# A change to a kernel

A Trainium2 kernel in raw Bass. Each change is traced through the code before it is run; then its result is given, and at the end why.

## The inputs

From the reference program:

~~~python
kernel_name = 'mk_decoder_postln_d1_seqx_r4_7a6ce6'
~~~

The reference program's inputs, by name, type and shape:

~~~text
x: float32 [4, 512, 256]
ctx_1024: float32 [4, 512, 256]
L0_attn_Wq: float32 [256, 256]
L0_attn_bq: float32 [256]
L0_attn_Wk: float32 [256, 256]
L0_attn_bk: float32 [256]
L0_attn_Wv: float32 [256, 256]
L0_attn_bv: float32 [256]
L0_attn_Wo: float32 [256, 256]
L0_attn_bo: float32 [256]
L0_xattn_Wq: float32 [256, 256]
L0_xattn_bq: float32 [256]
L0_xattn_Wk: float32 [256, 256]
L0_xattn_bk: float32 [256]
L0_xattn_Wv: float32 [256, 256]
L0_xattn_bv: float32 [256]
L0_xattn_Wo: float32 [256, 256]
L0_xattn_bo: float32 [256]
L0_ffn_gate_w: float32 [256, 8]
L0_ffn_gate_b: float32 [8]
L0_ffn_w1: float32 [8, 256, 1024]
L0_ffn_b1: float32 [8, 1024]
L0_ffn_w2: float32 [8, 1024, 256]
L0_ffn_b2: float32 [8, 256]
L0_ffn_ws1: float32 [256, 1024]
L0_ffn_bs1: float32 [1024]
L0_ffn_ws2: float32 [1024, 256]
L0_ffn_bs2: float32 [256]
~~~

## The kernel

This version passes the check below. Parts that the changes do not touch are left out, as marked.

~~~python
from contextlib import ExitStack
import concourse.bass as bass
from concourse import mybir
F = mybir.dt.float32
FR = mybir.dt.float32r
I32 = mybir.dt.int32
# ... lines 7 to 12 stand in the diff
NT = S // P
KD = D // P
E, HID = 8, 1024
NH = HID // P
HEADS, DH = 16, 16
HALF = HEADS // 2
PT_BANK = (0, 1, 4, 5)
QK_BANK = (6, 4, 7, 5)
UNITS = 16
SCALE1 = 1.0 / 16.0
# ... lines 23 to 26 left out
LOOPS = (TILES - 4) // 2
REST = 2 + 2 * LOOPS
SLOTS = TILES * P
CT = 2 * P
CHUNKS = T // CT
EARLY = 4
WARM = 24
WARM_B = 16
WARM_G = 5
WARM_E = 20
# ... lines 37 to 44 stand in the diff
          w1_d, b1T_d, w2_d, b2_d, ws1_d, bs1T_d, ws2_d, bs2_d, out_d):
    ctx = ExitStack()
    with ctx:
        def sb(name, shape, dt=F, stack=ctx):
            return stack.enter_context(nc.sbuf_tensor(name, shape, dt))
        def sem(name):
# ... lines 51 to 57 stand in the diff
        zero = sb("zero", [P, 1, 1])
        causal = sb("causal", [P, P])
        brow = sb("brow", [P, 3, D])
        bcol = sb("bcol", [P, 5, KD])
        logits = sb("logits", [P, B * NT, E])
        half_pow = sb("half_pow", [P, NT])
        stats = sb("stats", [P, NT, 6])
        mv = sb("mv", [P, 2, NT, 2])
        rstd = sb("rstd", [P, 2, NT])
        var_eps = sb("var_eps", [P, 2, NT])
# ... lines 68 to 70 left out
        pad_end = sb("pad_end", [P, TILES, 2])
        att = ExitStack()
        W_s = [sb("w1_s", [P, 4, 2, KD, D], FR, att)]
        q_stack = sb("q_stack", [P, HEADS, S], FR, att)
        W_s.append(sb("w2_s", [P, 4, 2, KD, D], FR, att))
        k_stack = sb("k_stack", [P, HEADS // 2, S], FR, att)
        a_s = sb("a_s", [P, 2, KD, S], FR, att)
        c_s = sb("c_s", [P, 2, KD, S], FR, att)
        q_s = sb("q_s", [P, KD, 2, S], FR, att)
        k_s = sb("k_s", [P, KD, 2, S], FR, att)
# ... lines 81 to 86 stand in the diff
        c_raw = sb("c_raw", [P, KD, S], F, att)
        v_wait = c_raw[:, :, :].rearrange("p k t -> p (k t)").rearrange("p (n d) -> p n d", n=NT)
        res = sb("res", [P, 2, NT, D], F, att)
        v_aug = sb("v_aug", [P, NT, HEADS, 32], F, att)
        pT = sb("pT", [P, 2, 2, 768], F, att)
        probs = pT[:, :, :, :].rearrange("p a b c -> p (a b c)")[:, 0:NT * S].rearrange(
            "p (n k) -> p n k", n=NT)
        pT_flat = pT[:, :, :, :].rearrange("p a b c -> p (a b c)")
        x2T = pT_flat[:, 0:KD * S].rearrange("p (k t) -> p k t", k=KD)
        lgT = pT_flat[:, KD * S:KD * S + P]
        raw2 = v_aug[:, :, :, :].rearrange("p a b c -> p (a b c)").rearrange(
            "p (w k n) -> p w k n", w=4, k=KD)
        attn = sb("attn", [P, NT, D], F, att)
        mx = sb("mx", [P, NT, HALF, 3], F, att)
        ncross = sb("ncross", [P, NT, HALF], F, att)
        dloc = sb("dloc", [P, 2, NT, HALF], F, att)
        wloc = sb("wloc", [P, NT, HALF], F, att)
        cw = sb("cw", [P, 4, NT, HALF], F, att)
        cmb = sb("cmb", [P, NT, HALF, DH], F, att)
        nmax = sb("nmax", [P, NT], F, att)
        den = sb("den", [P, 2, NT], F, att)
        turned = ExitStack()
        oT = sb("oT", [P, 2, 2, S], F, turned)
# ... lines 110 to 112 left out
        q1_s = sb("q1_s", [P, 2, KD, S], FR, att)
        att.close()
# ... lines 115 to 159 left out
        sb("kept", [P, EW], F, fin)
        yl = sb("yl", [P, B, NT, 2, D], F, fin)
        stats_f = sb("stats_f", [P, B, NT, 6], F, fin)
        mean_f = sb("mean_f", [P, B, NT, 2], F, fin)
        var_f, rstd_f, bias_f = (sb(n, [P, B, NT], F, fin) for n in ("var_f", "rstd_f", "bias_f"))
        fo = sb("fo", [P, B, NT, D], F, fin)
        fin.close()
        ps = ctx.enter_context(nc.psum_tensor("ps", [P, 8, 512], F))
        names = """x_in w1_in w2_in w1_hi w1_lo wvo_ps bvo_ps bvo bq_set b_in x_raw_in c_raw_in wsplit wsplit_hi consts consts2 masks xbo pad_set pad_out
          xa_hi xa_lo qk1_ps qk1_hi qk1_lo v1_ps v1_hi v1_lo s1_ps s1_max s1_exp p1_den
# ... lines 170 to 175 stand in the diff
          ws_hi ws1_lo ws2_lo sx_out sxT_ps sxT_out sx_hi sx_lo sh_ps sh_out sh_hi sh_lo sy_ps sy_out x_sum
          xT_ps xT_out meta_in h_ps h_out hT_ps hT_out y_ps y_sum y_out y_idx
          f_x f_x0 f_step f_var f_pow f_bias f_out o_sent
          """.split()
# ... lines 180 to 187 stand in the diff
            for n, (a, b) in enumerate(PARTS):
                m = nc.tensor.matmul(out, lhs(a), rhs(b), start=first and n == 0,
                                     stop=last and n == 2, skip_group_check=check)
            return m
        @block.sync
        def _(sp):
            for i in range(4):
                sp.dma_start(raw1[:, i, :, :], w_d[i].rearrange("(k p) n -> p k n", p=P)).then_inc(s["w1_in"], 16)
            sp.dma_start(x_raw[:, :, :], xT_d[:, 0:S].rearrange("(k p) t -> p k t", p=P)).then_inc(s["x_raw_in"], 16)
            sp.dma_start(bcol[:, :, :].rearrange("p i k -> p (i k)"), bcol_d).then_inc(s["b_in"], 16)
            sp.dma_start(brow[:, :, :], brow_d.partition_broadcast(P)).then_inc(s["b_in"], 16)
            sp.dma_start(gate_w[:, :, :], gate_w_d.rearrange("(k p) e -> p k e", p=P)).then_inc(s["b_in"], 16)
            sp.dma_start(gate_b[:, :], gate_b_d.rearrange("(p o) -> p o", o=1)).then_inc(s["b_in"], 16)
            for i in range(4):
                sp.dma_start(raw2[:, i, :, :], w_d[4 + i].rearrange("(k p) n -> p k n", p=P)).then_inc(s["w2_in"], 16)
            for b in range(B):
                sp.dma_start(X[:, NT * b:NT * b + NT, :],
                             x_d[b * S:(b + 1) * S, :].rearrange("(n p) d -> p n d", p=P)).then_inc(s["x_in"], 16)
            sp.dma_start(c_raw[:, :, :], cT_d[:, 0:S].rearrange("(k p) t -> p k t", p=P)).then_inc(s["c_raw_in"], 16)
            sp.wait_ge(s["pad_set"], 4)
# ... lines 208 to 233 stand in the diff
                             augT[:, :].bitcast(F)).then_inc(s["aug_in"], 16)
            def body(b, first, last):
                nb = (b + 1) % B
                if first:
                    sp.wait_ge(s["masks"], 1)
# ... lines 239 to 253 stand in the diff
                                 ws2_d.rearrange("(k p) n -> p k n", p=P)).then_inc(s["ws_in"], 16)
                aug_rows(b, 0)
# ... lines 256 to 272 stand in the diff
            body(B - 1, False, True)
            sp.wait_ge(s["lgT_out"], B)
            sp.wait_ge(s["x_kept"], 2 * B)
            sp.wait_ge(s["pad_out"], 32)
            sp.dma_start(b1T[:, 0:NH], bs1T_d).then_inc(s["eb_in"], 16)
            sp.dma_start(b1T[:, NH:], b1T_d).then_inc(s["eb_in"], 16)
            sp.dma_start(b2b[:, 0, :], bs2_d.partition_broadcast(P)).then_inc(s["eb_in"], 16)
            sp.dma_start(b2b[:, 1:, :], b2_d.partition_broadcast(P)).then_inc(s["eb_in"], 16)
            def load_expert(e):
# ... lines 282 to 311 left out
            for b in range(B):
                sp.dma_start(yl[:, b, :, :, :],
                             pair_out[2 * b * S:2 * (b + 1) * S, :].rearrange("(n p k) d -> p n k d", p=P, k=2))\
                    .then_inc(yl_in[b], 16)
            for b in range(B):
                sp.wait_ge(s["f_out"], b + 1)
                sp.dma_start(out_d[b * S:(b + 1) * S, :].rearrange("(n p) d -> p n d", p=P),
# ... lines 319 to 321 left out
        def _(pool):
            def split(dst, src, free, hi, lo, n):
                for sem_, value in free:
                    pool.wait_ge(s[sem_], value)
                nc.gpsimd.tensor_tensor(dst[:, 0, :, :], src[:, :, :], zero[:, :, :].broadcast_to([P, KD, S]), ALU.add)\
                    .then_inc(s[hi], 1)
                pool.wait_ge(s[hi], n + 1)
                nc.gpsimd.tensor_tensor(dst[:, 1, :, :], src[:, :, :], dst[:, 0, :, :].bitcast(F), ALU.subtract)\
                    .then_inc(s[lo], 1)
            nc.gpsimd.memset(zero[:, :, :], 0.0).then_inc(s["zeroed"], 1)
            pool.wait_ge(s["zeroed"], 1)
            split(a_s, x_raw, (("x_raw_in", 16),), "xa_hi", "xa_lo", 0)
            nc.gpsimd.memset(ident[:, :], 0.0).then_inc(s["consts"], 1)
            nc.gpsimd.memset(causal[:, :], 0.0).then_inc(s["consts"], 1)
            nc.gpsimd.memset(half_pow[:, :], -0.5).then_inc(s["consts"], 1)
            pool.wait_ge(s["consts"], 3)
            nc.gpsimd.affine_select(out=ident[:, :], in_=ident[:, :], compare_op=ALU.not_equal, fill=1.0,
                                    base=0, pattern=[[-1, P]], channel_multiplier=1).then_inc(s["consts"], 1)
            nc.gpsimd.affine_select(out=causal[:, :], in_=causal[:, :], compare_op=ALU.is_ge, fill=NEG,
                                    base=0, pattern=[[-1, P]], channel_multiplier=1).then_inc(s["consts"], 1)
# ... lines 342 to 347 stand in the diff
            pool.wait_ge(s["pad_set"], 3)
            nc.gpsimd.tensor_copy(pad_end[:, :, 0], pad_no[:, :]).then_inc(s["pad_set"], 1)
            pool.wait_ge(s["w2_in"], 16 * 4)
            for i in range(4):
                nc.gpsimd.tensor_copy(W_s[1][:, i, 0, :, :], raw2[:, i, :, :]).then_inc(s["wsplit_hi"], 1)
            for i in range(4):
                pool.wait_ge(s["wsplit_hi"], i + 1)
                nc.gpsimd.tensor_tensor(W_s[1][:, i, 1, :, :], raw2[:, i, :, :],
                                        W_s[1][:, i, 0, :, :].bitcast(F), ALU.subtract).then_inc(s["wsplit"], 1)
# ... lines 357 to 363 left out
            nc.gpsimd.memset(q_stack[:, :, :].bitcast(F), 0.0).then_inc(s["masks"], 1)
            nc.gpsimd.memset(mx[:, :, :, :], -NEG).then_inc(s["masks"], 1)
            pool.wait_ge(s["wsplit"], 4)
            nc.gpsimd.memset(v_aug[:, :, :, :], 0.0).then_inc(s["masks"], 1)
            pool.wait_ge(s["masks"], 3)
            nc.gpsimd.memset(v_aug[:, :, :, DH:DH + 1], 1.0).then_inc(s["masks"], 1)
# ... lines 370 to 376 left out
            def norm_x2(g, c):
                pool.wait_ge(s["ln_pow"], c + 1)
                rows = res[:, 1, :, :]
                nc.gpsimd.tensor_tensor(rows, rows, mv[:, 1, :, 0:1].broadcast_to([P, NT, D]), ALU.subtract)\
                    .then_inc(s["x2_sub"], 1)
                pool.wait_ge(s["x2_sub"], g + 1)
                nc.gpsimd.tensor_tensor(rows, rows, rstd[:, 1, :].unsqueeze(2).broadcast_to([P, NT, D]), ALU.mult)\
# ... lines 384 to 387 left out
            def body(b, first, last):
# ... lines 389 to 393 left out
                nc.gpsimd.tensor_tensor(v_aug[:, :, :, 0:DH], v_wait.rearrange("p n (h d) -> p n h d", d=DH),
                                        brow[:, 1:2, :].rearrange("p o (h d) -> p o h d", d=DH)
                                        .broadcast_to([P, NT, HEADS, DH]), ALU.add)\
# ... lines 397 to 412 left out
            pool.wait_ge(s["masks"], 4)
# ... lines 414 to 495 left out
        def _(act):
            def copy(out, in_, name):
                nc.scalar.activation(out, in_, ACT.Copy).then_inc(s[name], 1)
            def copy_bias(out, in_, bias, name):
                nc.scalar.activation(out, in_, ACT.Identity, bias=bias).then_inc(s[name], 1)
            def aug_rows(a, free):
# ... lines 502 to 504 left out
                copy(augT[:, :], ps[0:4 * HALF, 3, :], "augT_out")
            def glue_and_attention1(g, n, a, free):
# ... lines 507 to 515 left out
                if g is not None:
                    act.wait_ge(s["cb_out"], 2 * g + 1)
# ... lines 518 to 532 left out
                def turned(i):
                    act.wait_ge(s["pt_ps"], NT * n + i + 1)
                    at = i * (i + 1) // 2
                    copy(pT_s[:, 0, at:at + i + 1, :],
# ... lines 537 to 546 left out
            def gate_rows(g, bank):
                act.wait_ge(s["g_ps"], g + 1)
                copy(x2T, ps[:, bank:bank + 2, :], "g_out")
            def gate_logits(g, bank):
                act.wait_ge(s["lg_ps"], g + 1)
                copy_bias(lgT, ps[:, bank, 0:P], gate_b[:, 0:1], "lg_out")
            def project2(b, c, g):
                def projected(j):
                    dst, blk = (k_s, q_s)[j % 2], j // 2
                    act.wait_ge(s["qk2_ps"], 4 * b + j + 1)
                    copy_bias(dst[:, blk, 0, :], ps[:, QK_BANK[j], :], bcol[:, 4 - j % 2, blk:blk + 1], "qk2_hi")
# ... lines 558 to 561 left out
                if c is not None:
                    for away in k_away + q_away:
                        act.wait_ge(away, 16 * b)
                projected(0)
                if c is not None:
                    aug_rows(c + 1, True)
                projected(1)
                if c is not None:
                    if g is not None:
                        act.wait_ge(s["cb_out"], c)
                    local_weight(c, 0)
                if g is not None:
# ... lines 574 to 579 stand in the diff
                    copy(v_wait[:, 2 * i:2 * i + 2, :], ps[:, 6 + i, :].rearrange("p (n d) -> p n d", n=2), "v2_out")
            def half(a, c):
                if c is not None:
                    for u in range(UNITS):
                        m, i = u // 2, (u // 2) % NT
                        w = 2 * P * len(side_blocks(i))
                        bank = 2 if a is None and u % 2 else 4
                        at = 2 * UNITS * c + 2 * u
                        act.wait_ge(s["b_ps"], at + 1)
                        if m >= 2:
                            act.wait_ge(s["pv_done"], 8 * c + m - 1)
                        nc.scalar.activation(pT[:, m % 2, u % 2, 0:2 * P], ps[:, bank, 256:512], ACT.Exp, scale=SCALE2)\
                            .then_inc(s["b_exp"], 1)
                        act.wait_ge(s["b_ps"], at + 2)
                        nc.scalar.activation(pT[:, m % 2, u % 2, 2 * P:2 * P + w], ps[:, bank + 1, 0:w], ACT.Exp,
                                             scale=SCALE2).then_inc(s["b_exp"], 1)
# ... lines 596 to 601 left out
            def local_weight(c, h):
                nc.scalar.activation(wloc[:, :, :], dloc[:, h, :, :], ACT.Exp, scale=-SCALE2).then_inc(s["w_exp"], 1)
            def body(b, first, last):
# ... lines 605 to 609 left out
                else:
                    gate_rows(b - 1, 0)
                    aug_rows(2 * b + 1, True)
                    act.wait_ge(s["cb_out"], 2 * b)
# ... lines 614 to 627 left out
            def x_rows(c):
                nc.scalar.activation(xs[:, :, :], X[:, bass.ds(2 * c, 2), :], ACT.Copy).then_inc(s["sx_out"], 1)
# ... lines 630 to 664 left out
            def expert_tiles(table_expert):
# ... lines 666 to 677 left out
                def weight(t, q):
# ... lines 679 to 682 left out
                    nc.scalar.activation(yw[:, q, :], ysum[:, q, :], ACT.Copy, scale=meta[:, bass.ds(t, 1), 1])\
# ... lines 684 to 702 left out
            for b in range(B):
                act.wait_ge(s["f_bias"], b + 1)
                for n in range(NT):
                    last = nc.scalar.activation(fo[:, b, n, :], fo[:, b, n, :], ACT.Identity,
                                                scale=rstd_f[:, b, n:n + 1], bias=bias_f[:, b, n:n + 1])
                last.then_inc(s["f_out"], 1)
        @block.vector
        def _(dve):
            def lo_of(out, full, hi, name):
                nc.vector.tensor_tensor(out, full, hi.bitcast(F), ALU.subtract).then_inc(s[name], 1)
            def lo_of_bias(out, full, bias, hi, name):
                nc.vector.scalar_tensor_tensor(out=out, in0=full, scalar=bias, in1=hi.bitcast(F),
# ... lines 715 to 717 left out
            qk_hi = W_s[0][:, 0:2, 0, :, :].rearrange("p w k n -> p w (k n)")
            for i, scale in enumerate((SCALE1, 1.0)):
                nc.vector.tensor_scalar(qk_hi[:, i, :], qk[:, i, :], scale, None, ALU.mult).then_inc(s["w1_hi"], 1)
            for i, scale in enumerate((SCALE1, 1.0)):
                dve.wait_ge(s["w1_hi"], i + 1)
                nc.vector.scalar_tensor_tensor(out=W_s[0][:, i, 1, :, :].rearrange("p k n -> p (k n)"), in0=qk[:, i, :],
                                               scalar=scale, in1=qk_hi[:, i, :].bitcast(F),
                                               op0=ALU.mult, op1=ALU.subtract).then_inc(s["w1_lo"], 1)
            dve.wait_ge(s["b_in"], 64)
            nc.vector.tensor_scalar(bcol[:, 0, :], bcol[:, 0, :], SCALE1, None, ALU.mult).then_inc(s["bq_set"], 1)
            dve.wait_ge(s["wvo_ps"], 1)
            vo_hi = W_s[0][:, 2, 0, :, :].rearrange("p k n -> p (k n)")
            nc.vector.tensor_copy(vo_hi, ps[:, 0, :]).then_inc(s["w1_hi"], 1)
            dve.wait_ge(s["w1_hi"], 3)
            lo_of(W_s[0][:, 2, 1, :, :].rearrange("p k n -> p (k n)"), ps[:, 0, :], vo_hi, "w1_lo")
# ... lines 733 to 738 stand in the diff
                    last.then_inc(s["ln_step"], 1)
            def norm_var(c, slot):
                at = 3 * c
                dve.wait_ge(s["ln_step"], at + 1)
                nc.vector.memset(var_eps[:, slot, :], 0.0)
                for n in range(NT):
                    last = nc.vector.bn_aggr(mv[:, slot, n, :], stats[:, n, :])
                last.then_inc(s["ln_step"], 1)
                dve.wait_ge(s["ln_step"], at + 2)
                nc.vector.tensor_scalar(var_eps[:, slot, :], mv[:, slot, :, 1], EPS, None, ALU.add).then_inc(s["ln_step"], 1)
            def norm_x1(n, c):
                if n == 0:
                    dve.wait_ge(s["ln_pow"], c + 1)
                last = nc.vector.tensor_scalar(res[:, 0, n, :], res[:, 0, n, :], mv[:, 0, n, 0:1], rstd[:, 0, n:n + 1],
                                               ALU.subtract, ALU.mult)
# ... lines 754 to 775 left out
            def residual1(b):
                dve.wait_ge(s["p1_den"], b + 1)
                for i in range(NT):
                    if i % 2 == 0:
                        dve.wait_ge(s["w1_ps"], 2 * b + i // 2 + 1)
                    last = nc.vector.scalar_tensor_tensor(
                        out=res[:, 0, i, :], in0=ps[:, i // 2, (i % 2) * D:(i % 2 + 1) * D], scalar=den[:, 1, i:i + 1],
                        in1=X[:, bass.ds(NT * b + i, 1), :].rearrange("p o d -> p (o d)"), op0=ALU.mult, op1=ALU.add)
                last.then_inc(s["ln_res"], 1)
            def glue_and_attention1(g, n, kept):
# ... lines 786 to 810 left out
                def turned(i):
                    dve.wait_ge(s["pt_hi"], NT * n + i + 1)
                    at = i * (i + 1) // 2
                    lo_of(pT_s[:, 1, at:at + i + 1, :],
                          ps[:, PT_BANK[i], 0:(i + 1) * P].rearrange("p (j q) -> p j q", q=P),
                          pT_s[:, 0, at:at + i + 1, :], "pt_lo")
# ... lines 817 to 836 left out
            def gates(b, bank):
                dve.wait_ge(s["lgT_ps"], b + 1)
                nc.vector.tensor_copy(logits[:, bass.ts(b, NT), :],
                                      ps[:, bank, P:2 * P].rearrange("p (n e) -> p n e", e=32)[:, :, 0:E]).then_inc(s["lgT_out"], 1)
            def project2(b, g, c):
                def projected(j):
                    t, blk = (k_s, q_s)[j % 2], j // 2
                    dve.wait_ge(s["qk2_hi"], 4 * b + j + 1)
                    lo_of_bias(t[:, blk, 1, :], ps[:, QK_BANK[j], :], bcol[:, 4 - j % 2, blk:blk + 1], t[:, blk, 0, :],
                               "qk2_lo")
                dve.wait_ge(s["x1_hi"], b + 1)
                lo_of(a_s[:, 1, :, :], ps[:, 4:6, :], a_s[:, 0, :, :], "x1_lo")
                projected(0)
                projected(1)
                if c is not None:
                    if g is None:
                        dve.wait_ge(s["pad_out"], 32)
                    combine(c, 0)
                if g is not None:
# ... lines 856 to 861 stand in the diff
            def half(a, c, h, ln=None):
                if a is not None:
                    for u in range(UNITS):
                        p, n = u // NT, u % NT
                        k0, nb = max(n - 1, 0), 3 if 0 < n < NT - 1 else 2
                        r0 = k0 - n + 1
                        dve.wait_ge(s["a_ps"], UNITS * a + u + 1)
                        nc.vector.tensor_reduce(mx[:, n, 2 * p:2 * p + 2, r0:r0 + nb],
                                                ps[:, 2 * (u % 2):2 * (u % 2) + 2, 0:nb * P].rearrange("p h (b k) -> p h b k", k=P),
# ... lines 871 to 875 left out
                    at = 3 * a
# ... lines 877 to 879 left out
                    dve.wait_ge(s["a_red"], UNITS * a + UNITS)
                    nc.vector.tensor_reduce(ncross[:, :, :], mx[:, :, :, :], AX, ALU.min).then_inc(s["aug_step"], 1)
                    dve.wait_ge(s["aug_step"], at + 1)
                    nc.vector.tensor_tensor(dloc[:, h, :, :], mx[:, :, :, 1], ncross[:, :, :], ALU.subtract)
                    nc.vector.tensor_copy(by_pair(aug[:, :, 0, :]), ncross4).then_inc(s["aug_step"], 1)
                    dve.wait_ge(s["aug_step"], at + 2)
                    nc.vector.tensor_tensor(by_pair(aug[:, :, 1, :]), ncross4, by_pair(aug[:, :, 0, :]).bitcast(F), ALU.subtract)
                    nc.vector.tensor_copy(by_pair(aug[:, :, 2, :]), dloc4).then_inc(s["aug_step"], 1)
                    dve.wait_ge(s["aug_step"], at + 3)
# ... lines 889 to 894 left out
            def combine(c, h):
                def part(k, lo, hi):
                    x = ps[:, 0:NT, :].rearrange("p n (c g j d) -> p n c (g j) d", c=2, g=2, j=4)
                    return x[:, :, k, :, lo:hi]
                l_loc = part(0, DH, DH + 1).rearrange("p n j o -> p n (j o)")
                l_side = part(1, DH, DH + 1).rearrange("p n j o -> p n (j o)")
                at = 6 * c
                k = [0]
                def link(ins):
                    k[0] += 1
                    ins.then_inc(s["cb_step"], 1)
                    dve.wait_ge(s["cb_step"], at + k[0])
# ... lines 907 to 909 left out
                link(nc.vector.tensor_tensor(cw[:, 0, :, :], wloc[:, :, :], l_loc, ALU.mult))
                link(nc.vector.tensor_tensor(cw[:, 1, :, :], cw[:, 0, :, :], l_side, ALU.add))
                link(nc.vector.reciprocal(cw[:, 2, :, :], cw[:, 1, :, :]))
                link(nc.vector.tensor_tensor(cw[:, 0, :, :], wloc[:, :, :], cw[:, 2, :, :], ALU.mult))
                nc.vector.tensor_tensor(cmb[:, :, :, :], part(1, 0, DH),
                                        cw[:, 2, :, :].unsqueeze(3).broadcast_to([P, NT, HALF, DH]), ALU.mult)
                link(nc.vector.tensor_tensor(cw[:, 1, :, :], cw[:, 0, :, :], cw[:, 3, :, :], ALU.add))
                av = attn[:, :, h * P:(h + 1) * P].rearrange("p n (j d) -> p n j d", d=DH)
                link(nc.vector.tensor_tensor(av, part(0, 0, DH),
                                             cw[:, 1, :, :].unsqueeze(3).broadcast_to([P, NT, HALF, DH]), ALU.mult))
                nc.vector.tensor_tensor(av, av, cmb[:, :, :, :], ALU.add).then_inc(s["cb_out"], 1)
# ... lines 921 to 938 left out
            dve.wait_ge(s["masks"], 2)
# ... lines 940 to 986 left out
            for src, m, i, oh in ((logits, "m1", "i1", "oh1"), (R["lg2"], "m2", "i2", "oh2")):
                link(nc.vector.tensor_reduce(r1[m][:, :], src[:, :, :], AX, ALU.max))
                link(tt(R["t0"][:, :, :], src[:, :, :], bc(r1[m]), ALU.is_equal))
                link(tt(R["t0"][:, :, :], R["t0"][:, :, :], desc, ALU.mult))
                link(nc.vector.tensor_reduce(r1[i][:, :], R["t0"][:, :, :], AX, ALU.max))
                link(tt(R[oh][:, :, :], desc, bc(r1[i]), ALU.is_equal))
                if m == "m1":
                    link(nc.vector.scalar_tensor_tensor(out=R["lg2"][:, :, :], in0=R["oh1"][:, :, :], scalar=NEG,
                                                        in1=logits[:, :, :], op0=ALU.mult, op1=ALU.add))
# ... lines 996 to 1009 left out
            link(nc.vector.tensor_tensor_scan(end_e[:, :], one_e[:, :], nt_e[:, :], 0.0, ALU.mult, ALU.add))
            link(tt(beg_e[:, :], end_e[:, :], nt_e[:, :], ALU.subtract))
            link(nc.vector.tensor_scalar(beg_e[:, :], beg_e[:, :], float(P), None, ALU.mult))
# ... lines 1013 to 1015 left out
            for oh, sl in (("oh1", "s1"), ("oh2", "s2")):
                link(tt(R["t0"][:, :, :], R[oh][:, :, :], R["pos"][:, :, :], ALU.mult))
# ... lines 1018 to 1025 left out
            link(tt(r1["g2"][:, :], r1["e2"][:, :], r1["g1"][:, :], ALU.mult))
            for k, (g, sl) in enumerate((("g1", "s1"), ("g2", "s2"))):
# ... lines 1028 to 1092 left out
            def bias(b):
                dve.wait_ge(s["f_pow"], b + 1)
                nc.vector.scalar_tensor_tensor(out=bias_f[:, b, :], in0=mean_f[:, b, :, 0], scalar=-1.0,
                                               in1=rstd_f[:, b, :], op0=ALU.mult, op1=ALU.mult).then_inc(s["f_bias"], 1)
# ... lines 1097 to 1102 left out
        def _(pe):
            def keep_clock(n, w=None, bank=5):
                w = W_s[1][:, 0, 0, :, :].rearrange("p k n -> p (k n)") if w is None else w
                for _ in range(n):
                    nc.tensor.matmul(ps[:, bank, :], w[:, 0:P], w, start=True, stop=True)
            def turn(bank, src, name):
                for n in range(NT):
                    for k in range(KD):
                        m = nc.tensor.transpose(ps[:, bank + k, n * P:(n + 1) * P], src(n)[:, k * P:(k + 1) * P], ident[:, :])
# ... lines 1112 to 1114 left out
            def rows_of(bank, src, w, i, name, half=None):
                for n in range(NT) if half is None else range(2 * half, 2 * half + 2):
                    for k in range(KD):
                        m = mm3(pe, ps[:, bank + n // 2, (n % 2) * D:(n % 2 + 1) * D],
                                lambda l: src[:, l, k, n * P:(n + 1) * P], lambda l: w[:, i, l, k, :],
# ... lines 1120 to 1122 left out
            def aug_rows(a):
                pe.wait_ge(s["aug_ready"], a + 1)
                for n in range(NT):
                    m = nc.tensor.transpose(ps[0:4 * HALF, 3, n * P:(n + 1) * P],
                                            aug[:, n, :, :].rearrange("p r h -> p (r h)").bitcast(F), ident[:, :])
                m.then_inc(s["augT_ps"], 1)
            def glue_and_attention1(g, n, a, c, done):
                w = W_s[0]
# ... lines 1131 to 1154 left out
                if c is not None:
                    turn_out(c, a)
                    if n is None:
                        keep_clock(WARM)
# ... lines 1159 to 1164 left out
                if g is not None:
                    pe.wait_ge(s["cb_out"], 2 * g + 2)
# ... lines 1167 to 1171 left out
                if g is not None:
                    turn(2, lambda r: attn[:, r, :], "at_ps")
                    if n is None:
                        keep_clock(WARM // 2)
                if n is not None:
                    pe.wait_ge(s["qk1_lo"], 4 * n + 4)
                    if isinstance(n, int) and n == 0:
                        pe.wait_ge(s["consts"], 7)
# ... lines 1180 to 1186 left out
                if g is not None:
                    pe.wait_ge(s["at_lo"], g + 1)
                    rows_of(2, a_s, W_s[1], 3, "w2_ps")
                    if n is None:
                        keep_clock(WARM)
                if n is not None:
                    pe.wait_ge(s["v1_lo"], 2 * n + 2)
                    for i in range(NT):
                        pe.wait_ge(s["s1_exp"], NT * n + i + 1)
                        for j in range(i + 1):
                            m = nc.tensor.transpose(ps[:, PT_BANK[i], j * P:(j + 1) * P], probs[:, i, j * P:(j + 1) * P],
                                                    ident[:, :])
# ... lines 1199 to 1206 left out
                    if g is None:
                        keep_clock(WARM, w[:, 0, 0, :, :].rearrange("p k n -> p (k n)"))
                if g is not None and n is not None:
                    keep_clock(WARM_G)
                pe.wait_ge(s["ln_res"], done)
            def gate_logits(g, bank):
                pe.wait_ge(s["g_out"], g + 1)
                for k in range(KD):
                    for n in range(NT):
                        m = nc.tensor.matmul(ps[32 * n:32 * n + E, bank, 0:P], gate_w[:, k, :], x2T[:, k, n * P:(n + 1) * P],
                                             start=k == 0, stop=k == KD - 1, skip_group_check=True)
                m.then_inc(s["lg_ps"], 1)
            def gates(g, bank):
                pe.wait_ge(s["lg_out"], g + 1)
                nc.tensor.transpose(ps[:, bank, P:2 * P], lgT, ident[:, :]).then_inc(s["lgT_ps"], 1)
            def project2(b, c, g):
                w = W_s[1]
                def projected(j):
                    src, blk = (c_s, a_s)[j % 2], j // 2
                    for k in range(KD):
                        m = mm3(pe, ps[:, QK_BANK[j], :], lambda l: w[:, 1 - j % 2, l, k, blk * P:(blk + 1) * P],
                                lambda l: src[:, l, k, :], k == 0, k == KD - 1)
# ... lines 1229 to 1233 left out
                if g is not None:
                    pe.wait_ge(s["a_red"], UNITS * (c + 2))
# ... lines 1236 to 1243 left out
                pe.wait_ge(s["x1_lo"], b + 1)
                projected(1)
                if c is not None:
                    if g is not None:
                        pe.wait_ge(s["g_out"], g + 1)
                    turn_out(c, c + 1)
                if g is not None:
                    pe.wait_ge(s["qk2_lo"], 4 * b + 2)
                    gate_logits(g, 4)
                projected(2)
# ... lines 1254 to 1265 stand in the diff
                def pv_local(m):
                    g, i = m // NT, m % NT
                    pe.wait_ge(s["b_exp"], 2 * (UNITS * c + 2 * m + 2) - 1)
                    if i == 0 and (full or g):
                        pe.wait_ge(s["oc_out"], 2 * c + g)
                    for j in range(4):
                        nc.tensor.matmul(ps[32 * j:32 * j + 32, 6, i * P:(i + 1) * P],
                                         v_aug[:, i, hc * HALF + 4 * g + j, :],
                                         pT[:, m % 2, j // 2, (j % 2) * P:(j % 2 + 1) * P],
                                         start=True, stop=True, skip_group_check=True)
                def pv_sides(m):
                    g, i = m // NT, m % NT
                    sides = side_blocks(i)
                    pe.wait_ge(s["b_exp"], 2 * (UNITS * c + 2 * m + 2))
# ... lines 1280 to 1282 left out
                    for j in range(4):
                        out = ps[32 * j:32 * j + 32, 7, :].rearrange("p (n q) -> p n q", q=P)[:, sides[0]:sides[-1] + 1:2, :]
                        last = nc.tensor.matmul(
                            out, v_aug[:, i, hc * HALF + 4 * g + j, :],
                            pT[:, m % 2, j // 2, 2 * P + (j % 2) * w:2 * P + (j % 2 + 1) * w].rearrange("p (n q) -> p n q", q=P),
                            start=i == 0, stop=True, skip_group_check=True)
                    last.then_inc(s["pv_done"], 1)
                if c is not None:
                    pe.wait_ge(s["k_ones"], 1)
                    pe.wait_ge(s["aug_in"], 16 * (c + 1))
                for u in range(UNITS):
                    if a is not None:
# ... lines 1295 to 1303 stand in the diff
                            m = nc.tensor.matmul(ps[:, 2 * (u % 2) + j, 0:nb * P],
                                                 q_stack[0:96, ha * HALF + PAIRS * j + p, n * P:(n + 1) * P],
                                                 k_stack[0:96, ha * (HALF // 2) + p, k0 * P:(k0 + nb) * P],
                                                 start=True, stop=True)
                        m.then_inc(s["a_ps"], 1)
                    if c is not None:
                        g, i, p = u // 8, (u // 2) % NT, hc * (HALF // 2) + 2 * (u // 8) + u % 2
                        bank = 2 if a is None and u % 2 else 4
                        old = u - 1 if a is not None else u - 2
                        waits = old >= 0 or (a is not None and full)
                        if waits:
                            pe.wait_ge(s["b_exp"], 2 * (UNITS * c + old) + 1)
                        sides = side_blocks(i)
                        at = hc * HALF + p % PAIRS
                        qv = q_stack[:, at:at + PAIRS + 1:PAIRS, :]
                        nc.tensor.matmul(ps[:, bank, 256:512].rearrange("p (h q) -> p h q", h=2),
                                         k_stack[0:100, p, i * P:(i + 1) * P], qv[0:100, :, i * P:(i + 1) * P],
                                         start=True, stop=True).then_inc(s["b_ps"], 1)
                        if waits:
                            pe.wait_ge(s["b_exp"], 2 * (UNITS * c + old) + 2)
                        w = 2 * len(sides) * P
                        nc.tensor.matmul(ps[:, bank + 1, 0:w].rearrange("p (h n q) -> p h n q", h=2, q=P),
# ... lines 1326 to 1332 left out
                if c is not None:
                    pv_local(UNITS // 2 - 1)
                    pv_sides(UNITS // 2 - 1)
            def turn_out(c, a):
                pe.wait_ge(s["oc_out"], 2 * c + 2)
                pe.wait_ge(s["os_out"], 2 * c + 2)
                for n in range(NT):
                    if n == NT - 1 and a is not None:
                        pe.wait_ge(s["augT_out"], a + 1)
                    for k in range(2):
                        for g in range(2):
                            m = nc.tensor.transpose(ps[:, n, (2 * k + g) * P:(2 * k + g + 1) * P],
                                                    oT[:, g, k, n * P:(n + 1) * P], ident[:, :])
                m.then_inc(s["cb_ps"], 1)
            def body(b, first, last):
# ... lines 1348 to 1356 left out
                else:
                    pe.wait_ge(s["a_red"], UNITS * (2 * b + 2))
# ... lines 1359 to 1364 left out
                    keep_clock(WARM_B)
                    gates(b - 1, 4)
                    pe.wait_ge(s["lgT_out"], b)
                pe.wait_ge(s["cb_out"], 2 * b + 1)
# ... lines 1369 to 1380 left out
            def turn_chunk(c, first=False):
# ... lines 1382 to 1384 left out
                for k in range(KD):
                    for n in range(2):
                        m = nc.tensor.transpose(ps[:, 7, k * CT + n * P:k * CT + (n + 1) * P],
                                                xs[:, n, k * P:(k + 1) * P], ident[:, :])
                m.then_inc(s["sxT_ps"], 1)
            def shared_hidden(c, first=False):
                pe.wait_ge(s["sx_lo"], c + 1)
                for j in range(NH // 2):
                    if not first:
                        pe.wait_ge(s["sh_out"], 4 * c + j - 3)
                    for i in range(2):
                        for k in range(KD):
                            at = k * HID + (2 * j + i) * P
                            m = mm3(pe, ps[:, j, i * CT:(i + 1) * CT], lambda l: ws_s[:, l, at:at + P],
                                    lambda l: xT_s[:, l, k, :], k == 0, k == KD - 1)
                    m.then_inc(s["sh_ps"], 1)
            def shared_output(c, first=False):
                if not first:
                    pe.wait_ge(s["sy_out"], c)
                for h in range(NH):
                    if h % (NH // 2) == 0:
                        pe.wait_ge(s["sh_lo"], 2 * c + h // (NH // 2) + 1)
                    at = KD * HID + h * D
                    for n in range(2):
                        m = mm3(pe, ps[:, 4 + n, 0:D], lambda l: h_s[:, l, h, n * P:(n + 1) * P],
                                lambda l: ws_s[:, l, at:at + D], h == 0, h == NH - 1)
# ... lines 1411 to 1430 left out
            keep_clock(WARM_E, ws_s[:, 0, 0:512], 6)
# ... lines 1432 to 1435 left out
            def expert_tiles(w):
                def turn_x(t, q):
# ... lines 1438 to 1440 left out
                    for k in range(KD):
                        m = nc.tensor.transpose(ps[:, 7 * q, k * P:(k + 1) * P],
                                                xs[:, q, k * P:(k + 1) * P], ident[:, :])
# ... lines 1444 to 1459 left out
                def turn_h(t):
# ... lines 1461 to 1463 left out
                    for c in range(NH):
                        m = nc.tensor.transpose(ps[:, 4 + c // 4, (c % 4) * P:(c % 4 + 1) * P],
                                                hp[:, c * P:(c + 1) * P], ident[:, :])
# ... lines 1467 to 1519 left out
def kernel(**inputs):
# ... lines 1521 to 1527 left out
    order = np.arange(D).reshape(2, PAIRS, 2, DH).transpose(0, 2, 3, 1).reshape(D)
# ... lines 1529 to 1544 left out
    t = {n: nc.dram_tensor(f"in_{n}", arrays[f"in_{n}"].shape, F, kind="ExternalInput").ap() for n in lay}
    out = nc.dram_tensor("out", (T, D), F, kind="ExternalOutput").ap()
# ... lines 1547 to 1549 left out
    return r.results[0]["out"].reshape(B, S, D)
~~~

## The check

Each version is built for the chip and then run in the instruction-level simulator with its race detector on. The run must end, and the outputs must be finite and agree with the reference within bounds. A version can fail by a data race, a semaphore race, a deadlock, NaN or inf, wrong values, a read of memory that it has not written, or a refusal by the build. The simulator fills memory that was never written with NaN and refuses most reads of bytes that still belong to an earlier tile.

## Change 1, to the kernel above

~~~diff
--- before.py
+++ after.py
@@ -7,6 +7,7 @@
 ACT = mybir.ActivationFunctionType
 ALU = mybir.AluOpType
 AX = mybir.AxisListType.X
+AXY = mybir.AxisListType.XY
 P = 128
 B, S, D = 4, 512, 256
 T = B * S
@@ -37,8 +38,9 @@
 ROW = D + 2
 PARTS = ((0, 0), (0, 1), (1, 0))
 PAIRS = HALF // 2
-STACK_DMAS = 3 + 2 * 3
+KEY_DMAS = 3
 LATE_DMAS = 2 * 3
+STACK = 96
 def side_blocks(i):
     return [n for n in (i - 1, i + 1) if 0 <= n < NT]
 def build(nc, x_d, xT_d, cT_d, w_d, brow_d, bcol_d, gate_w_d, gate_b_d,
@@ -51,7 +53,7 @@
             return ctx.enter_context(nc.semaphore(name))
         slot_rows = nc.dram_tensor("slot_rows", (SLOTS, ROW), F, kind="Internal").ap()
         k_rows = nc.dram_tensor("k_rows", (2, 2, P, S), F, kind="Internal").ap()
-        q_rows = nc.dram_tensor("q_rows", (2, 2, P, S), F, kind="Internal").ap()
+        q_rows = nc.dram_tensor("q_rows", (2, P, S), F, kind="Internal").ap()
         pair_out = nc.dram_tensor("pair_out", (2 * T + SLOTS, D), F, kind="Internal").ap()
         X = sb("X", [P, B * NT, D])
         ident = sb("ident", [P, P])
@@ -81,6 +83,8 @@
         v_s = sb("v_s", [P, 2, NT, D], FR, att)
         pT_s = sb("pT_s", [P, 2, NT * (NT + 1) // 2, P], FR, att)
         mask_s = sb("mask_s", [P, 2, P], FR, att)
+        sel = W_s[0][:, 3, :, :, :].rearrange("p l k n -> p (l k n)")[:, 0:PAIRS * 160].rearrange("p (g c) -> p g c", g=PAIRS)
+        parity = sb("parity", [P, 2], F, att)
         aug = sb("aug", [P, NT, 4, HALF], FR, att)
         augT = sb("augT", [4 * HALF, S], FR, att)
         x_raw = sb("x_raw", [P, KD, S], F, att)
@@ -170,6 +174,7 @@
           pt_ps pt_hi pt_lo w1_ps ln_res ln_step ln_pow x1_out x2_sub x2_out x_kept zeroed k_ones
           x1_ps x1_hi x1_lo ctx_hi ctx_lo qk2_ps qk2_hi qk2_lo aug_in v_set
           a_ps a_red aug_step aug_ready augT_ps augT_out b_ps b_exp pv_done oc_out os_out
+          sel_set parity_set sel_ps sel_act sel_dve
           cb_ps w_exp cb_step cb_out v2_ps v2_out at_ps at_hi at_lo w2_ps
           g_ps g_out lg_ps lg_out lgT_ps lgT_out
           ws_in we_in eb_in r_step r_exp r_exp_in r_ps table_ready slots_ready
@@ -180,8 +185,10 @@
         s = {n: sem("s_" + n) for n in names}
         xs_in, yw_sent, st_step, st_sent = ([sem(f"s_{n}{q}") for q in range(2)]
                                             for n in ("xs_in", "yw_sent", "st_step", "st_sent"))
-        k_away, q_away = ([sem(f"s_{n}_away{h}_{part}") for h in range(2) for part in ("hi", "lo")] for n in "kq")
-        stacked, stacked_late = ([sem(f"s_{n}{h}") for h in range(2)] for n in ("stacked", "stacked_late"))
+        k_away = [sem(f"s_k_away{h}_{part}") for h in range(2) for part in ("hi", "lo")]
+        q_away = [sem(f"s_q_away_{part}") for part in ("hi", "lo")]
+        stacked = [sem(f"s_stacked{h}") for h in range(2)]
+        stacked_late = sem("s_stacked_late")
         yl_in = [sem(f"s_yl_in{b}") for b in range(B)]
         block = ctx.enter_context(nc.Block())
         def mm3(pe, out, lhs, rhs, first=True, last=True, check=False):
@@ -208,26 +215,30 @@
             sp.dma_start(slot_rows[:, 0:D].rearrange("(i p) d -> p i d", p=P),
                          attn[:, 0:1, :].broadcast_to([P, TILES, D])).then_inc(s["pad_out"], 16)
             sp.dma_start(slot_rows[:, D:].rearrange("(i p) d -> p i d", p=P), pad_end[:, :, :]).then_inc(s["pad_out"], 16)
-            def rows_away(b, h, rows, src, away, j):
+            def keys_away(b, h):
                 for part, ready in enumerate(("qk2_hi", "qk2_lo")):
-                    sp.wait_ge(s[ready], 4 * b + 2 * h + j)
-                    sp.dma_start(rows[h, part], src[:, h, part, :].bitcast(F)).then_inc(away[2 * h + part], 16)
+                    sp.wait_ge(s[ready], 4 * b + 2 * h + 1)
+                    sp.dma_start(k_rows[h, part], k_s[:, h, part, :].bitcast(F)).then_inc(k_away[2 * h + part], 16)
+            def queries_away(b):
+                for part, ready in enumerate(("qk2_hi", "qk2_lo")):
+                    sp.wait_ge(s[ready], 4 * b + 4)
+                    sp.dma_start(q_rows[part], q_s[:, 1, part, :].bitcast(F)).then_inc(q_away[part], 16)
             def stack_keys(b, h):
                 for part, secs in ((0, (0, 2)), (1, (1,))):
                     sp.wait_ge(k_away[2 * h + part], 16 * b + 16)
                     for sec in secs:
                         sp.dma_start(k_stack[32 * sec:32 * sec + 32, h * PAIRS:(h + 1) * PAIRS, :].bitcast(F),
                                      k_rows[h, part].rearrange("(r g) t -> r g t", g=PAIRS)).then_inc(stacked[h], 16)
-            def stack_queries(b, h):
-                for part_done, g0 in ((stacked, 0), (stacked_late, PAIRS // 2)):
+            def stack_queries(b):
+                for part_done, g0 in ((stacked[1], 0), (stacked_late, PAIRS // 2)):
                     for part, secs in ((0, (0, 1)), (1, (2,))):
-                        sp.wait_ge(q_away[2 * h + part], 16 * b + 16)
+                        sp.wait_ge(q_away[part], 16 * b + 16)
                         for sec in secs:
                             for par in range(2):
-                                r, at = 32 * sec + 16 * par, h * HALF + PAIRS * par + g0
+                                r, at = 32 * sec + 16 * par, HALF + PAIRS * par + g0
                                 sp.dma_start(q_stack[r:r + 16, at:at + PAIRS // 2, :].bitcast(F),
-                                             q_rows[h, part].rearrange("(a r g) t -> a r g t", a=2, g=PAIRS)
-                                             [par][:, g0:g0 + PAIRS // 2, :]).then_inc(part_done[h], 16)
+                                             q_rows[part].rearrange("(a r g) t -> a r g t", a=2, g=PAIRS)
+                                             [par][:, g0:g0 + PAIRS // 2, :]).then_inc(part_done, 16)
             def aug_rows(b, h):
                 sp.wait_ge(s["augT_out"], 2 * b + h + 1)
                 sp.dma_start(q_stack[96:100, h * HALF:(h + 1) * HALF, :].bitcast(F),
@@ -239,15 +250,15 @@
                 else:
                     sp.wait_ge(s["b_ps"], 2 * UNITS * (2 * b - 1))
                 stack_keys(b, 0)
-                stack_queries(b, 0)
-                rows_away(b, 1, k_rows, k_s, k_away, 1)
-                rows_away(b, 1, q_rows, q_s, q_away, 2)
+                keys_away(b, 1)
+                queries_away(b)
                 if not last:
                     sp.wait_ge(s["xa_lo"], b + 1)
                     sp.dma_start(x_raw[:, :, :], xT_d[:, bass.ts(nb, S)].rearrange("(k p) t -> p k t", p=P))\
                         .then_inc(s["x_raw_in"], 16)
                 else:
                     sp.wait_ge(s["w1_ps"], 2 * B)
+                    sp.wait_ge(s["sel_ps"], PAIRS * B)
                     sp.dma_start(ws[:, 0:KD * HID].rearrange("p (k n) -> p k n", k=KD),
                                  ws1_d.rearrange("(k p) n -> p k n", p=P)).then_inc(s["ws_in"], 16)
                     sp.dma_start(ws[:, KD * HID:].rearrange("p (k n) -> p k n", k=NH),
@@ -256,17 +267,14 @@
                 if not first:
                     sp.wait_ge(s["b_ps"], 2 * UNITS * (2 * b))
                 stack_keys(b, 1)
-                stack_queries(b, 1)
+                stack_queries(b)
                 if not last:
                     sp.wait_ge(s["v_set"], b + 1)
                     sp.dma_start(c_raw[:, :, :], cT_d[:, bass.ts(nb, S)].rearrange("(k p) t -> p k t", p=P))\
                         .then_inc(s["c_raw_in"], 16)
-                    rows_away(b + 1, 0, k_rows, k_s, k_away, 1)
+                    keys_away(b + 1, 0)
                 aug_rows(b, 1)
-                if not last:
-                    rows_away(b + 1, 0, q_rows, q_s, q_away, 2)
-            rows_away(0, 0, k_rows, k_s, k_away, 1)
-            rows_away(0, 0, q_rows, q_s, q_away, 2)
+            keys_away(0, 0)
             body(0, True, False)
             with sp.Fori(1, B - 1) as b:
                 body(b, False, False)
@@ -342,6 +350,11 @@
             pool.wait_ge(s["consts"], 5)
             nc.gpsimd.tensor_copy(mask_s[:, 0, :], ident[:, :]).then_inc(s["consts"], 1)
             nc.gpsimd.tensor_copy(mask_s[:, 1, :], causal[:, :]).then_inc(s["consts"], 1)
+            nc.gpsimd.memset(sel.bitcast(F), 0.0).then_inc(s["sel_set"], 1)
+            pool.wait_ge(s["sel_set"], 1)
+            for at in (0, 32, 128):
+                nc.gpsimd.tensor_copy(sel[:, :, at:at + 32], ident[:, :].rearrange("p (c g) -> p g c", g=PAIRS))\
+                    .then_inc(s["sel_set"], 1)
             nc.gpsimd.memset(attn[:, 0, :], 0.0).then_inc(s["pad_set"], 1)
             nc.gpsimd.memset(pad_end[:, :, :], 0.0).then_inc(s["pad_set"], 1)
             nc.gpsimd.iota(pad_no[:, :], pattern=[[P, TILES]], base=2 * T, channel_multiplier=1).then_inc(s["pad_set"], 1)
@@ -574,6 +587,15 @@
                     gate_logits(g, 4)
                 projected(2)
                 projected(3)
+                if c is None:
+                    act.wait_ge(s["parity_set"], 1)
+                    act.wait_ge(s["masks"], 1)
+                for p in (0, 2):
+                    act.wait_ge(s["sel_ps"], PAIRS * b + p + 1)
+                    for par in range(2):
+                        last = nc.scalar.activation(q_stack[0:STACK, PAIRS * par + p, :], ps[0:STACK, p, :], ACT.Copy,
+                                                    scale=parity[0:STACK, par:par + 1])
+                    last.then_inc(s["sel_act"], 1)
                 act.wait_ge(s["ctx_lo"], b + 1)
                 for i in range(2):
                     act.wait_ge(s["v2_ps"], 2 * b + i + 1)
@@ -733,6 +755,9 @@
             dve.wait_ge(s["bvo_ps"], 1)
             nc.vector.tensor_tensor(brow[:, 0, :], ps[:, 1, 0:D], brow[:, 0, :], ALU.add).then_inc(s["bvo"], 1)
             nc.vector.memset(k_stack[96:P, :, :].bitcast(F), 1.0).then_inc(s["k_ones"], 1)
+            dve.wait_ge(s["consts"], 5)
+            nc.vector.tensor_reduce(parity[:, :], ident[:, :].rearrange("p (k a r) -> p a k r", a=2, r=DH), AXY, ALU.max)\
+                .then_inc(s["parity_set"], 1)
             def norm_stat(n, slot, c=None):
                 last = nc.vector.bn_stats(stats[:, n, :], res[:, slot, n, :])
                 if c is not None:
@@ -856,6 +881,15 @@
                     gates(g, 4)
                 projected(2)
                 projected(3)
+                if c is None:
+                    dve.wait_ge(s["parity_set"], 1)
+                    dve.wait_ge(s["masks"], 1)
+                for p in (1, 3):
+                    dve.wait_ge(s["sel_ps"], PAIRS * b + p + 1)
+                    for par in range(2):
+                        last = nc.vector.tensor_scalar(q_stack[0:STACK, PAIRS * par + p, :], ps[0:STACK, p, :],
+                                                       parity[0:STACK, par:par + 1], None, ALU.mult)
+                    last.then_inc(s["sel_dve"], 1)
             def out_cross(c, g):
                 dve.wait_ge(s["pv_done"], 8 * c + 4 * g + 4)
                 nc.vector.tensor_copy(oT[:, g, 1, :], ps[:, 7, :]).then_inc(s["os_out"], 1)
@@ -1254,12 +1288,23 @@
                 if g is not None:
                     gates(g, 4)
                 projected(3)
+                if c is None:
+                    pe.wait_ge(s["sel_set"], 4)
+                    pe.wait_ge(s["masks"], 1)
+                else:
+                    pe.wait_ge(s["cb_out"], c + 1)
+                pe.wait_ge(s["qk2_lo"], 4 * b + 2)
+                for p in range(PAIRS):
+                    for l in range(2):
+                        m = nc.tensor.matmul(ps[0:STACK, p, :], sel[:, p, 64 * l:64 * l + STACK], q_s[:, 0, l, :],
+                                             start=l == 0, stop=l == 1)
+                    m.then_inc(s["sel_ps"], 1)
                 for i in range(2):
                     pe.wait_ge(s["qk2_lo"], 4 * b + 1 + 2 * i)
                     rows_of(6, c_s, w, 2, "v2_ps", i)
+                pe.wait_ge(s["qk2_lo"], 4 * b + 4)
                 if c is None:
-                    keep_clock(WARM, bank=0)
-                pe.wait_ge(s["qk2_lo"], 4 * b + 4)
+                    keep_clock(WARM, bank=5)
                 if g is not None:
                     pe.wait_ge(s["lgT_out"], g + 1)
             def half(b, a, c, ha, hc, full, v2=None):
@@ -1295,9 +1340,12 @@
                         p, n = u // NT, u % NT
                         k0, nb = max(n - 1, 0), 3 if 0 < n < NT - 1 else 2
                         if u == 0:
-                            pe.wait_ge(stacked[ha], 16 * STACK_DMAS * (b + 1))
-                        if u == UNITS // 2:
-                            pe.wait_ge(stacked_late[ha], 16 * LATE_DMAS * (b + 1))
+                            pe.wait_ge(stacked[ha], 16 * (KEY_DMAS + (LATE_DMAS if ha else 0)) * (b + 1))
+                        if ha and u == UNITS // 2:
+                            pe.wait_ge(stacked_late, 16 * LATE_DMAS * (b + 1))
+                        if not ha and u < 2:
+                            pe.wait_ge(s["sel_act"], 2 * b + u + 1)
+                            pe.wait_ge(s["sel_dve"], 2 * b + u + 1)
                         if u >= 2:
                             pe.wait_ge(s["a_red"], UNITS * a + u - 1)
                         for j in range(2):
~~~

### Trace

1. Hunks, in order.
- `AXY`, `KEY_DMAS = 3`, `STACK = 96`: constants; `STACK_DMAS` (9) is removed.
- `q_rows` shrinks to (2, P, S) in DRAM.
- `sel` is a view of `W_s[0][:, 3]`; `parity` [P, 2] is new in `att`.
- Five semaphores are added; `q_away` becomes two, `stacked_late` one.
- SP: `rows_away` is split into `keys_away` and `queries_away`; `stack_queries` handles half 1 only; a `sel_ps` wait is added before the `ws` load.
- Pool builds `sel`. DVE builds `parity`.
- ACT and DVE in `project2` write `q_stack[0:96, 0:8]` from PSUM banks 0 to 3.
- PE gains 8 selection matmuls; `keep_clock` moves to bank 5 and after a wait; the waits in `half` change.

2. Is the selection the same permutation as the DMA? `sel[:, g, at + c]` = `ident[p, 4c+g]`, so row c picks partition 4c+g. The old DMA put partition 64a+4r+g on row 16a+r, and c = 16a+r gives that partition. For l=0, columns 0:96 give pick, pick, zero. For l=1, columns 64:160 give zero, zero, pick. Rows 0–31 and 32–63 get hi and 64–95 get lo, matching `((0, (0, 1)), (1, (2,)))`. One times a float32r part plus zeros leaves the values unchanged.

3. Is the parity mask right? "p (k a r) -> p a k r" with a=2, r=16 gives column 32k+16a+r, so `parity[p, a]` is 1 where (p mod 32)//16 = a. Head `PAIRS * par + p` keeps rows 16par..16par+15 of each 32-row section and writes zero elsewhere, as the memset plus DMA did. The reduction takes [P,2,4,16] to [P,2], three free dims in. The scale operand is a [96,1] fp32 column; ACT Copy with a pointer scale already appears in `weight`.

4. Is all of `sel` written before it is read? The memset covers 640 of the 1024 floats of index 3, which is exactly `sel`. The copies wait `sel_set` 1, and PE waits `sel_set` 4. `ident` is final because Pool waits `consts` 5. Printed uses of `W_s[0]` are indices 0:2 and 2 only. Left-out lines could touch index 3, but none is printed. DVE's parity waits `consts` 5; Pool reaches that count without needing DVE in any printed line.

5. Can `ws` overwrite `sel` too early? The load waits `sel_ps` 4·4=16; there are four increments in each of four `project2` calls, so 16 is exactly the last. Is that wait a cycle? SP first issues `stack_keys(3,0)`, `keys_away(3,1)` and `queries_away(3)`. The selection of b=3 needs `qk2_lo` 14, `cb_out` and `away` counts of 48, which earlier bodies supply. It does not need `aug_rows(3,0)`, issued later by SP. No cycle appears.

6. PSUM banks 0–3 before the selection. With c present, `turn_out` fills them, `combine(c,0)` on DVE reads them, and `cb_out` reaches c+1; PE waits `cb_out` c+1. The augT copy out of bank 3 is covered by the `augT_out` wait inside `turn_out`, and gate rows by `g_out`. With c None, the last printed reader is `residual1` on banks 0 and 1, and PE waits `ln_res`.

7. PSUM banks after the selection. ACT reads bank 0 at `sel_ps` 4b+1 and bank 2 at 4b+3; DVE reads bank 1 at 4b+2 and bank 3 at 4b+4. The two engines hold different banks, and PE moves on to others; the Trainium skill's PSUM page makes collisions a matter of bank × quadrant. Then `half` writes banks 0,1 at u=0 after `sel_act` and `sel_dve` 2b+1 (p=0 and p=1 finished), and banks 2,3 at u=1 after 2b+2. For b=0 these are 1 and 2; for b=3, 7 and 8. Every slot is freed before reuse.

8. `q_stack` heads. u=0..3 use heads 0 and 4, written by ACT p=0. u=4..7 use 1 and 5, from DVE p=1. u=8 onward need p=2, p=3, covered by the u=1 waits. Each increment is on the second of two writes, and the ACT and DVE queues are strict FIFO by the skill's PSUM page. Overwriting an earlier batch: the reads for c=2b-2 are PE matmuls ahead of the selection, since `turn_out(c, ...)` needs `oc_out` 2c+2; matmuls complete in order per the Trainium skill's TensorE page, so `sel_ps` orders them. The Pool zeroing is the first of the four `masks` increments, and ACT, DVE and PE each wait `masks` 1 on the first trip.

9. `q_s` reuse. Block 1 is read by `queries_away`, and ACT waits both `q_away` at 16b before `project2(b)` rewrites it. Block 0 is now read by PE alone; the next write follows `qk2_ps` of a later PE matmul. The reads wait `qk2_lo` 4b+2, which sits behind `qk2_hi` 4b+2. For b=3 that is 14, reached by `projected(1)` on DVE ahead of `combine`.

10. DMA counts. `stacked[0]`: three key DMAs, wait 48(b+1). `stacked[1]`: 3+6, wait 144(b+1). `stacked_late`: six, wait 96(b+1), only with `ha`. Is `q_rows` rewritten while being read? `queries_away(b+1)` follows SP's wait for `b_ps` 2·16·(2b+1); those score matmuls end in a half whose u=0 and u=8 waited `stacked[1]` and `stacked_late`. The stack reads have then landed. `keys_away(b+1,0)` needs only the first projection, as previously.

11. `keep_clock` in bank 5: `QK_BANK[3]` is 5, and the wait `qk2_lo` 4b+4 now precedes it, so ACT's and DVE's reads of bank 5 are over. The following `half` with c None does not use bank 5.

12. Engine order in `project2`. PE runs projected(3), selection, then v2. ACT runs projected(3), copies for p=0 and 2, then v2 copies. DVE runs projected(3), then p=1 and 3. The selection waits on nothing from v2, and v2 waits only `qk2_lo`, issued before the new DVE code. No deadlock.

13. Space. Printed outer tensors up to `var_eps` take 21276 bytes. Printed `att` without the 8 bytes of `parity`, plus `oT`: 49152 (two W, k_stack) + 32768 + 40960 (a, c, q, k, v) + 10240 + 1024 + 2560 + 8192 + 8192 + 8192 + 12288 + 4096 + 1408 + 2048 + 48 + 8192 = 189360. The sum is 210636 of about 212992, leaving 2356 for `parity`, `pad_end`, the gate tensors and left-out lines. Those lines (68–70, 110–112) prevent a full total; growth is 8 bytes plus any rounding. The shift could also move late overlays against `att` tensors in left-out lines 115–159; nothing printed shows a clash.

14. Weighing. No fault follows from the printed lines. The riskiest new access is the ACT/DVE write to `q_stack` and read of banks 0–3 against PE's score matmuls, closed by `pe.wait_ge(s["sel_act"], 2 * b + u + 1)` and its `sel_dve` twin. Residual risk lies in the unseen use of `W_s[0][:, 3]` and the tight space. The forecast is a pass.

Verdict before the run: it passes the check (chance of passing: 82 in 100).

### Result

The version passed the check. It also gave the right result on a Trainium2 chip.

## Why change 1 passed

A near version failed with a data race:

~~~text
PsumBankConflict: PSUM bank conflict (core 0): DVE READ(ps) and the earlier Activation READ(ps) both use PSUM bank 0, partitions 0-31, and nothing orders them: the earlier instruction is Activation instruction #20 and engine DVE is only synchronized with Activation instructions through #19.
Prior Instruction I-764 : ACT Activation wait:S[s_sel_ps]>=1 out=[dt.float32r@q_stack_set:[[8192, 96], [1, 512]]] in=[dt.float32@ps_set:[[4096, 96], [1, 512]], 0, dt.float32@parity_set:[[2, 96], [1, 1]], 0] func=ActivationFunctionType.Copy  update:S[s_sel_act]++1
[cut]
~~~

From that version to this one (the hunks that bear on the fault; one other is left out):

~~~diff
--- before.py
+++ after.py
@@ -589,8 +590,11 @@
                 if c is None:
                     act.wait_ge(s["parity_set"], 1)
-                for p in range(PAIRS):
+                    act.wait_ge(s["masks"], 1)
+                for p in (0, 2):
                     act.wait_ge(s["sel_ps"], PAIRS * b + p + 1)
-                    nc.scalar.activation(q_stack[0:STACK, p, :], ps[0:STACK, p, :], ACT.Copy, scale=parity[0:STACK, 0:1])\
-                        .then_inc(s["sel_act"], 1)
+                    for par in range(2):
+                        last = nc.scalar.activation(q_stack[0:STACK, PAIRS * par + p, :], ps[0:STACK, p, :], ACT.Copy,
+                                                    scale=parity[0:STACK, par:par + 1])
+                    last.then_inc(s["sel_act"], 1)
                 act.wait_ge(s["ctx_lo"], b + 1)
                 for i in range(2):
@@ -881,8 +885,10 @@
                     dve.wait_ge(s["parity_set"], 1)
                     dve.wait_ge(s["masks"], 1)
-                for p in range(PAIRS):
+                for p in (1, 3):
                     dve.wait_ge(s["sel_ps"], PAIRS * b + p + 1)
-                    nc.vector.tensor_scalar(q_stack[0:STACK, PAIRS + p, :], ps[0:STACK, p, :], parity[0:STACK, 1:2], None,
-                                            ALU.mult).then_inc(s["sel_dve"], 1)
+                    for par in range(2):
+                        last = nc.vector.tensor_scalar(q_stack[0:STACK, PAIRS * par + p, :], ps[0:STACK, p, :],
+                                                       parity[0:STACK, par:par + 1], None, ALU.mult)
+                    last.then_inc(s["sel_dve"], 1)
             def out_cross(c, g):
                 dve.wait_ge(s["pv_done"], 8 * c + 4 * g + 4)
@@ -1338,7 +1344,7 @@
                         if ha and u == UNITS // 2:
                             pe.wait_ge(stacked_late, 16 * LATE_DMAS * (b + 1))
-                        if not ha and n == 0:
-                            pe.wait_ge(s["sel_act"], PAIRS * b + p + 1)
-                            pe.wait_ge(s["sel_dve"], PAIRS * b + p + 1)
+                        if not ha and u < 2:
+                            pe.wait_ge(s["sel_act"], 2 * b + u + 1)
+                            pe.wait_ge(s["sel_dve"], 2 * b + u + 1)
                         if u >= 2:
                             pe.wait_ge(s["a_red"], UNITS * a + u - 1)
~~~

The change most easily breaks where the selected queries leave PSUM banks 0 to 3 for `q_stack`: each bank must feed two heads, `p` and `PAIRS + p`, with different parity masks. Here each bank has one reader. ACT runs `for p in (0, 2):` and DVE `for p in (1, 3):`, and each engine does both `par` copies of its bank. In these copies two engines therefore never read the same bank.

In the near version both engines ran `for p in range(PAIRS):` after the same `sel_ps` wait, ACT with `parity[0:STACK, 0:1]` and DVE with `parity[0:STACK, 1:2]`. The message names that: a DVE read and an ACT read of bank 0, partitions 0-31, the ACT instruction waiting `s_sel_ps>=1` and writing `q_stack`. Nothing ordered them.

The deciding rule is in the message and in the Trainium skill's PSUM page: two engines on one bank × quadrant collide, reads against reads included. The page reports wrong data and status 1004 on the chip.

The release of the banks follows the split: `pe.wait_ge(s["sel_act"], 2 * b + u + 1)` and the `sel_dve` wait hold u=0 until p=0 and p=1 are copied, and u=1 until p=2 and p=3 are.

The trace in hindsight. Step 7 decided it: "the two engines hold different banks". Its counts recount correctly, 1 and 2 for b=0 and 7 and 8 for b=3.

Step 8 closes reuse of `q_stack` by PE's in-order completion and `sel_ps`, and that holds. Step 5's 16 is four increments in each of four batches.

Step 13's printed sums recount to 21276 and 189360, but it could not form the total; the build's acceptance settles space. Steps 4 and 13 left open unseen users of `W_s[0][:, 3]` and overlays in left-out lines; the pass with the race detector settles both for the simulator, and the chip run gave the right result.

Two statements are too wide, though neither changes the verdict. Step 9's "read by PE alone" is false as worded: `lo_of_bias` on DVE also reads the hi part of block 0, and the `qk2_lo` wait that PE makes before the selection orders that read before any rewrite. Step 13's list for `att` omits the printed `q1_s`, 8192 bytes, which fits only if it reuses room such as that of `oT`; left-out lines 110 to 112 do not show this. The other steps hold.

To carry over. When a PSUM result must be copied out twice with different scales, check that both copies of a bank run on one engine or are ordered by a semaphore, because two engines reading one bank and quadrant collide.
